# A change to a kernel

A Trainium2 kernel in raw Bass. Each change is traced through the code before it is run; then its result is given, and at the end why.

## The inputs

From the reference program:

~~~python
kernel_name = 'mk_flamingo_gated_d1_seqx_r4_4e5f4d'
~~~

The reference program's inputs, by name, type and shape:

~~~text
x: float32 [8, 256, 512]
ctx_2048: float32 [8, 256, 512]
mask_BxS2_bk0: bool [8, 256]
g_xattn: float32 [1]
g_ffn: float32 [1]
L0_ffn_w_router: float32 [8, 512]
L0_ffn_w_gate: float32 [8, 192, 512]
L0_ffn_w_up: float32 [8, 192, 512]
L0_ffn_w_down: float32 [8, 512, 192]
~~~

## The kernel

This version passes the check below.

~~~python
import concourse.bass as bass
from concourse import mybir
from concourse.alu_op_type import AluOpType as ALU
from contextlib import ExitStack
B, S, D = 8, 256, 512
T = B * S
E, I = 8, 192
NTK = 16
NT = 39
NTP = 40
KC = 4
DW = 520
ROWS = T + 128
NU = 5 * E
NST = 8
SPLIT = [0, 1, 1] + [2] * 19
NXT = 7
EPS = 1e-5
RB = 6
SCALE = float(D) ** -0.5
def flamingo(nc, x, ctxn, ctxt, mask, gates, wr, wgu, wd1, wd2, cst, cstb, out):
    fp32 = mybir.dt.float32
    f32r = mybir.dt.float32r
    bf16 = mybir.dt.bfloat16
    i32 = mybir.dt.int32
    u32 = mybir.dt.uint32
    ACT = mybir.ActivationFunctionType
    AX = mybir.AxisListType
    x2s = nc.dram_tensor("x2s", [ROWS, DW], fp32, kind="Internal").ap()
    ctx = ExitStack()
    with ctx:
        def sb(name, shape, dt=fp32, where=None):
            return (where or ctx).enter_context(nc.sbuf_tensor(name, shape, dt))
        def pb(name):
            return ctx.enter_context(nc.psum_tensor(name, [128, 512], fp32))
        def sem(name):
            return ctx.enter_context(nc.semaphore(name))
        WGh = sb("WGh", [128, E, KC, 2 * I], f32r)
        WGl = sb("WGl", [128, E, KC, 2 * I], f32r)
        WD1h = sb("WD1h", [128, E, D], f32r)
        WD1l = sb("WD1l", [128, E, D], f32r)
        WD2 = sb("WD2", [128, E, D], f32r)
        WGhf = WGh[:].rearrange("p e k c -> p (e k c)")
        WGlf = WGl[:].rearrange("p e k c -> p (e k c)")
        CS = sb("CS", [128, 446])
        ident = CS[:, 0:128]
        io128 = CS[:, 128:256]
        tv = CS[:, 256:272]
        io8 = CS[:, 272:304].rearrange("p (i k e) -> p i k e", i=2, k=2)
        lte = CS[:, 320:336].rearrange("p (a e) -> p a e", a=2)
        lq = CS[:, 336:337]
        eq = CS[:, 337:338]
        rcol = CS[:, 338:339]
        eps2 = CS[:, 340:341]
        mhalf = CS[:, 341:342]
        io40 = CS[:, 342:382]
        ones64 = CS[:, 382:446]
        CB = sb("CB", [128, 272], bf16)
        tri = CB[:, 0:128]
        onesb = CB[:, 128:256]
        idb = CB[0:B, 256:264]
        ebr = CB[0:1, 264:272]
        WR = sb("WR", [128, KC, E])
        rs1 = sb("rs1", [128, 16])
        rs2 = sb("rs2", [128, 16])
        nb1 = sb("nb1", [128, 16])
        nb2 = sb("nb2", [128, 16])
        mv1 = sb("mv1", [128, 16, 2])
        mv2 = sb("mv2", [128, 16, 2])
        st = sb("st", [128, 2, 6])
        nmx = sb("nmx", [128, 16])
        rsum = sb("rsum", [128, 16])
        rinv = sb("rinv", [128, 16])
        GB = sb("GB", [128, 10])
        comb = sb("comb", [128, 16, E])
        Rn = sb("Rn", [128, 9, E], bf16)
        Rt = sb("Rt", [128, E], bf16)
        MS = sb("MS", [128, 8, 2, E], bf16)
        IXI = sb("IXI", [128, NTP], i32)
        ER = sb("ER", [1, NTP], i32)
        a = ExitStack()
        X = sb("X", [128, NXT, D], where=a)
        CT = sb("CT", [128, 2, KC, S], where=a)
        CX = sb("CX", [128, 2, 2, D], where=a)
        XL = sb("XL", [128, D], where=a)
        XLT = sb("XLT", [128, 2, KC, 128], where=a)
        P = sb("P", [128, 2, S], where=a)
        PT = sb("PT", [128, 2, 2, 128], where=a)
        Y2 = sb("Y2", [128, 2, D], where=a)
        Y2T = sb("Y2T", [128, KC, 128], where=a)
        WS = sb("WS", [128, 2, 512], where=a)
        TA = sb("TA", [128, 4, 128], f32r, where=a)
        TB = sb("TB", [128, 4, 128], f32r, where=a)
        Z = Y2[:].rearrange("p i d -> p (i d)")[:, 0:DW]
        mrow = sb("mrow", [B, S], mybir.dt.uint8, where=a)
        mbf = P[0:B, 0, :]
        mb = sb("mb", [B, S], bf16, where=a)
        gr = sb("gr", [B, 2], where=a)
        gt = sb("gt", [B, 2], where=a)
        va = sb("va", [B, 1], where=a)
        gv = sb("gv", [B, 10], where=a)
        mx = sb("mx", [128, 2, 8], where=a)
        ix = sb("ix", [128, 2, 8], u32, where=a)
        dd = sb("dd", [128, 2, 1], where=a)
        e2 = sb("e2", [128, 2, 1], where=a)
        den = sb("den", [128, 2, 1], where=a)
        cc = sb("cc", [128, 2, 2], where=a)
        OH = sb("OH", [128, 2, 2, E], where=a)
        pc = sb("pc", [128, 2, 2, E], where=a)
        pr = sb("pr", [128, 2, 2, E], where=a)
        sl = sb("sl", [128, 2, 2], where=a)
        Qi = sb("Qi", [128, 2, 2], i32, where=a)
        rr = sb("rr", [128, 2, 2], where=a)
        nti = sb("nti", [128, E], i32, where=a)
        ntf = sb("ntf", [128, E], where=a)
        pn = sb("pn", [128, 2, E], where=a)
        sv = sb("sv", [128, 2], where=a)
        bad = sb("bad", [128, 1], where=a)
        jq = sb("jq", [128, 1], where=a)
        sel = sb("sel", [128, NTP], where=a)
        selE = sb("selE", [128, NTP, E], bf16, where=a)
        eq8 = lte[:, 1, :]
        Tsb = sb("Tsb", [128, 128], where=a)
        zz = P[:, 0, 0:NTP]
        a.close()
        b_ = ExitStack()
        NX = 6
        XG = sb("XG", [128, NX, DW], where=b_)
        XTh = sb("XTh", [128, 2, KC, 128], f32r, where=b_)
        XTl = sb("XTl", [128, 2, KC, 128], f32r, where=b_)
        SG = sb("SG", [128, 2, I], where=b_)
        H = sb("H", [128, 2, 256], where=b_)
        HTh = sb("HTh", [128, 2, 2, 128], f32r, where=b_)
        HTl = sb("HTl", [128, 2, 2, 128], f32r, where=b_)
        YT = sb("YT", [128, 3, D], where=b_)
        EJ = sb("EJ", [128, NTP, E], where=b_)
        cj8 = sb("cj8", [128, 2, E], where=b_)
        cj = sb("cj", [128, 4], where=b_)
        b_.close()
        A0, A1, S0, S1, PO, PL, PC, PTB = [pb(n) for n in ("A0", "A1", "S0", "S1", "PO", "PL", "PC", "PTB")]
        SC = [S0, S1]
        def LG(b):
            return PL if b < B - 1 else A0
        s_c = sem("s_c")
        s_m = sem("s_m")
        s_cb2 = sem("s_cb2")
        s_x = [sem(f"s_xb{i}") for i in range(NXT)]
        s_ct = [sem(f"s_ct{i}") for i in range(2)]
        s_cx = [sem(f"s_cx{i}") for i in range(2)]
        s_ws = [sem(f"s_ws{i}") for i in range(NST)]
        s_z = sem("s_z")
        s_zd = sem("s_zd")
        s_d = sem("s_d")
        s_gt = sem("s_gt")
        s_gv = sem("s_gv")
        s_gb = sem("s_gb")
        s_gbc = sem("s_gbc")
        s_mb = sem("s_mb")
        s_st1 = sem("s_st1")
        s_rs1 = sem("s_rs1")
        s_xl = sem("s_xl")
        s_nb1 = sem("s_nb1")
        s_nb2 = sem("s_nb2")
        s_t1 = sem("s_t1")
        s_xt = sem("s_xt")
        s_sc = sem("s_sc")
        s_mx = sem("s_mx")
        s_ex = sem("s_ex")
        s_tp = sem("s_tp")
        s_pt = sem("s_pt")
        s_pv = sem("s_pv")
        s_x2 = sem("s_x2")
        s_st2 = sem("s_st2")
        s_rs2 = sem("s_rs2")
        s_y2 = sem("s_y2")
        s_t2 = sem("s_t2")
        s_y2t = sem("s_y2t")
        s_rt = sem("s_rt")
        s_lc = sem("s_lc")
        s_dd = sem("s_dd")
        s_e2 = sem("s_e2")
        s_ms = sem("s_ms")
        s_rn = sem("s_rn")
        s_ms0 = sem("s_ms0")
        s_cum = sem("s_cum")
        s_cr = sem("s_cr")
        s_cb = sem("s_cb")
        s_oh = sem("s_oh")
        s_tab = sem("s_tab")
        s_wh = sem("s_wh")
        s_wl = sem("s_wl")
        s_so = [sem(f"s_so{i}") for i in range(4)]
        s_sy = [sem(f"s_sy{i}") for i in range(2)]
        s_scb = sem("s_scb")
        s_cnt = sem("s_cnt")
        s_tsb = sem("s_tsb")
        s_sel = sem("s_sel")
        s_ixp = sem("s_ixp")
        s_ixi = sem("s_ixi")
        s_erp = sem("s_erp")
        s_er = sem("s_er")
        s_ejp = sem("s_ejp")
        s_ej = sem("s_ej")
        s_g = [sem(f"s_g{i}") for i in range(NX)]
        s_tx = sem("s_tx")
        s_xh = sem("s_xh")
        s_xlo = sem("s_xlo")
        s_gu = sem("s_gu")
        s_sg = sem("s_sg")
        s_h = sem("s_h")
        s_th = sem("s_th")
        s_hh = sem("s_hh")
        s_hl = sem("s_hl")
        s_dn = sem("s_dn")
        s_cj = sem("s_cj")
        s_y = sem("s_y")
        s_add = sem("s_add")
        block = ctx.enter_context(nc.Block())
        def wunit(u):
            e, n = u // 5, u % 5
            if n < 3:
                c = slice(1536 * e + 512 * n, 1536 * e + 512 * n + 512)
                return wgu[3 * e + n], WGlf[:, c].bitcast(fp32), WGhf[:, c], WGlf[:, c]
            if n == 4:
                return wd2[e], WS[:, e % 2, :], WD2[:, e, :], WD2[64:128, e, :]
            return wd1[e], WD1l[:, e, :].bitcast(fp32), WD1h[:, e, :], WD1l[:, e, :]
        def units(s):
            return range(*[min(NU, sum(SPLIT[:max(0, n)])) for n in (s, s + 1)])
        STEPS = NTK + 9
        @block.sync
        def _(sp):
            def loadx(k):
                if k >= NXT:
                    sp.wait_ge(s_so[(k - NXT) % 4], 16 * ((k - NXT) // 4 + 1))
                    sp.wait_ge(s_y2, k - NXT + 1)
                sp.dma_start(X[:, k % NXT, :], x[k // 2][:, k % 2, :]).then_inc(s_x[k % NXT], 16)
            def loadct(b):
                if b >= 2:
                    sp.wait_ge(s_sc, 2 * (b - 1))
                sp.dma_start(CT[:, b % 2, :, :], ctxt[b]).then_inc(s_ct[b % 2], 16)
            def loadcx(b):
                if b >= 2:
                    sp.wait_ge(s_pv, 2 * (b - 1))
                sp.dma_start(CX[:, b % 2, :, :], ctxn[b]).then_inc(s_cx[b % 2], 16)
            def rows(to, k):
                return to[k // 2 * S:(k // 2 + 1) * S, :].rearrange("(p i) d -> p i d", i=2)[:, k % 2, :]
            def loadw(u):
                if u >= 10 and u % 5 == 4:
                    sp.wait_ge(s_wl, u - 9)
                sp.dma_start(wunit(u)[1], wunit(u)[0]).then_inc(s_ws[u % NST], 16)
            loadx(0)
            sp.dma_start(CS[:, :], cst).then_inc(s_c, 16)
            sp.dma_start(mrow[:], mask).then_inc(s_m, 16)
            sp.dma_start(gr[:, :], gates).then_inc(s_m, 16)
            sp.dma_start(CB[:, :], cstb).then_inc(s_cb2, 16)
            loadx(1)
            loadct(0)
            loadcx(0)
            loadx(2)
            sp.dma_start(WR[:, :, :], wr).then_inc(s_cb2, 16)
            loadx(3)
            loadct(1)
            loadcx(1)
            for u in units(1):
                loadw(u)
            for k in range(4, NXT):
                loadx(k)
            sp.wait_ge(s_z, 1)
            sp.dma_start(x2s[T:ROWS, :], Z).then_inc(s_zd, 16)
            sp.dma_start(out[T:ROWS, :], Z[:, 0:D]).then_inc(s_zd, 16)
            for s in range(STEPS + 2):
                if s % 2 == 1 and 2 <= (s + 1) // 2 < B:
                    loadct((s + 1) // 2)
                if s % 2 == 0 and 2 <= s // 2 < B:
                    loadcx(s // 2)
                if NXT <= s + 3 < NTK:
                    loadx(s + 3)
                for u in units(s + 2):
                    loadw(u)
                k = s - 4
                if 0 <= k < NTK:
                    sp.wait_ge(s_y2, k + 1)
                    sp.dma_start(rows(x2s, k)[:, 0:D], Y2[:, k % 2, :]).then_inc(s_sy[k % 2], 16)
                k = s - 3
                if 0 <= k < NTK:
                    sp.wait_ge(s_x2, k + 1)
                    sp.dma_start(rows(out, k), X[:, k % NXT, :]).then_inc(s_so[k % 4], 16)
                if s >= 9 and s % 2 == 1 and (s - 9) // 2 < B:
                    b = (s - 9) // 2
                    sp.wait_ge(s_cb, b + 1)
                    sp.dma_start(x2s[b * S:(b + 1) * S, D:DW].rearrange("(p i) d -> p i d", i=2),
                                 comb[:, 2 * b:2 * b + 2, :]).then_inc(s_scb, 16)
        @block.gpsimd
        def _(pool):
            pool.memset(Z, 0.0).then_inc(s_z, 1)
            pool.wait_ge(s_c, 16)
            last = [None]
            def settle():
                if last[0]:
                    pool.wait_ge(*last[0])
            def rstd(mv, k, rs, s_in, s_out):
                last[0] = (s_out, k + 1)
                pool.wait_ge(s_in, k + 1)
                pool.tensor_tensor(out=rs[:, k:k + 1], in0=mv[:, k, 1:2], in1=mhalf, op=ALU.pow).then_inc(s_out, 1)
            def lo(u):
                pool.wait_ge(s_wh, u + 1)
                _, raw, hi, low = wunit(u)
                half = u % 5 == 4
                p = slice(64, 128) if half else slice(0, 128)
                if half:
                    settle()
                pool.tensor_tensor(out=low, in0=raw[p], in1=hi[p].bitcast(fp32), op=ALU.subtract).then_inc(s_wl, 1)
                last[0] = (s_wl, u + 1)
                if half:
                    settle()
            rstd(mv1, 0, rs1, s_st1, s_rs1)
            rstd(mv1, 1, rs1, s_st1, s_rs1)
            for s in range(STEPS):
                if s != NTK + 2:
                    for u in units(s - 1)[0:1]:
                        lo(u)
                if 0 <= s - 3 < NTK:
                    rstd(mv2, s - 3, rs2, s_st2, s_rs2)
                for u in units(s - 1)[0 if s == NTK + 2 else 1:]:
                    lo(u)
                if s + 2 < NTK:
                    rstd(mv1, s + 2, rs1, s_st1, s_rs1)
            pool.wait_ge(s_ixi, 1)
            pool.wait_ge(s_zd, 32)
            pool.wait_ge(s_sy[0], 16 * 8)
            pool.wait_ge(s_sy[1], 16 * 8)
            pool.wait_ge(s_scb, 16 * 8)
            for i in range(4):
                pool.wait_ge(s_so[i], 16 * 4)
            def gather(j):
                if j >= NX:
                    pool.wait_ge(s_tx, j - NX + 1)
                    pool.wait_ge(s_cj, j - NX + 1)
                pool.indirect_dma_start(out=XG[:, j % NX, :], out_offset=None, in_=x2s,
                                        in_offset=bass.IndirectOffsetOnAxis(ap=IXI[:, j:j + 1], axis=0))\
                    .then_inc(s_g[j % NX], 16)
            for j in range(NX):
                gather(j)
            for j in range(NT):
                pool.wait_ge(s_y, j + 1)
                if j:
                    pool.wait_ge(s_add, 16 * j)
                pool.indirect_dma_start(out=out, out_offset=bass.IndirectOffsetOnAxis(ap=IXI[:, j:j + 1], axis=0),
                                        in_=YT[:, j % 3, :], in_offset=None, compute_op=ALU.add)\
                    .then_inc(s_add, 16)
                if j + NX < NT:
                    gather(j + NX)
            pool.wait_ge(s_add, 16 * NT)
        @block.scalar
        def _(act):
            act.wait_ge(s_m, 32)
            act.activation(gt[:, :], gr[:, :], ACT.Tanh).then_inc(s_gt, 1)
            def ev1(k):
                act.wait_ge(s_t1, k + 1)
                if k >= 2:
                    act.wait_ge(s_sc, k - 1)
                act.activation(XLT[:, k % 2, :, :], A0[:, :].rearrange("p (k c) -> p k c", k=KC), ACT.Copy)\
                    .then_inc(s_xt, 1)
            def exp(k):
                act.wait_ge(s_mx, k + 1)
                if k >= 2:
                    act.wait_ge(s_tp, k - 1)
                act.activation(P[:, k % 2, :], SC[k % 2][:, 0:S], ACT.Exp, bias=nmx[:, k:k + 1], scale=SCALE,
                               accum_out=rsum[:, k:k + 1]).then_inc(s_ex, 1)
            def evp(k):
                act.wait_ge(s_tp, k + 1)
                if k >= 2:
                    act.wait_ge(s_pv, k - 1)
                act.activation(PT[:, k % 2, :, :], SC[k % 2][:, 256:512].rearrange("p (k c) -> p k c", k=2),
                               ACT.Copy).then_inc(s_pt, 1)
            def ev2(k):
                act.wait_ge(s_t2, k + 1)
                if k >= 1:
                    act.wait_ge(s_rt, k)
                act.activation(Y2T[:, :, :], A1[:, :].rearrange("p (k c) -> p k c", k=KC), ACT.Copy)\
                    .then_inc(s_y2t, 1)
            def xln(k):
                act.wait_ge(s_nb1, k + 1)
                if k:
                    act.wait_ge(s_t1, k)
                act.activation(XL[:, :], X[:, k % NXT, :], ACT.Identity, bias=nb1[:, k:k + 1],
                               scale=rs1[:, k:k + 1]).then_inc(s_xl, 1)
            def x2ln(k):
                act.wait_ge(s_nb2, k + 1)
                if k == 0:
                    act.wait_ge(s_zd, 32)
                if k >= 2:
                    act.wait_ge(s_t2, k - 1)
                    act.wait_ge(s_sy[k % 2], 16 * (k // 2))
                act.activation(Y2[:, k % 2, :], X[:, k % NXT, :], ACT.Identity, bias=nb2[:, k:k + 1],
                               scale=rs2[:, k:k + 1]).then_inc(s_y2, 1)
            def hi(u):
                act.wait_ge(s_ws[u % NST], 16 * (u // NST + 1))
                act.activation(wunit(u)[2], wunit(u)[1], ACT.Copy).then_inc(s_wh, 1)
            xln(0)
            for s in range(STEPS):
                if 0 <= s - 4 < NTK:
                    ev2(s - 4)
                if s < NTK:
                    ev1(s)
                if s + 1 < NTK:
                    xln(s + 1)
                if 0 <= s - 2 < NTK:
                    evp(s - 2)
                if s >= 7 and s % 2 == 1 and (s - 7) // 2 < B:
                    b = (s - 7) // 2
                    act.wait_ge(s_dd, b + 1)
                    if b:
                        act.wait_ge(s_cb, b)
                    act.activation(e2[:, :, :], dd[:, :, :], ACT.Exp).then_inc(s_e2, 1)
                if 0 <= s - 3 < NTK:
                    x2ln(s - 3)
                if 0 <= s - 1 < NTK:
                    exp(s - 1)
                for u in units(s):
                    hi(u)
            act.activation(rsum[:, 0:1], rinv[:, 0:1], ACT.Silu)
            act.wait_ge(s_ejp, 1)
            act.wait_ge(s_ixi, 1)
            act.activation(EJ[:, :, :], PL[:, 0:NTP * E].rearrange("p (j e) -> p j e", e=E), ACT.Copy,
                           scale=GB[:, 8:9])\
                .then_inc(s_ej, 1)
            def xhi(j):
                act.wait_ge(s_tx, j + 1)
                if j >= 2:
                    act.wait_ge(s_gu, j - 1)
                act.activation(XTh[:, j % 2, :, :], (A0, A1)[j % 2][:, :].rearrange("p (k c) -> p k c", k=KC),
                               ACT.Copy).then_inc(s_xh, 1)
            def silu(j):
                act.wait_ge(s_gu, j + 1)
                if j >= 2:
                    act.wait_ge(s_h, j - 1)
                act.activation(SG[:, j % 2, :], SC[j % 2][:, 0:I], ACT.Silu).then_inc(s_sg, 1)
            def hhi(j):
                act.wait_ge(s_th, j + 1)
                if j >= 2:
                    act.wait_ge(s_dn, j - 1)
                act.activation(HTh[:, j % 2, :, :], (PC, PTB)[j % 2][:, 0:256].rearrange("p (k c) -> p k c", k=2),
                               ACT.Copy).then_inc(s_hh, 1)
            def yev(j):
                act.wait_ge(s_dn, j + 1)
                act.wait_ge(s_cj, j + 1)
                if j >= 3:
                    act.wait_ge(s_add, 16 * (j - 2))
                act.activation(YT[:, j % 3, :], (PO, PL)[j % 2][:, :], ACT.Copy, scale=cj[:, j % 4:j % 4 + 1])\
                    .then_inc(s_y, 1)
            xhi(0)
            for j in range(NT + 1):
                if j < NT:
                    silu(j)
                if j + 1 < NT:
                    xhi(j + 1)
                if j >= 1:
                    yev(j - 1)
                if j < NT:
                    hhi(j)
        @block.vector
        def _(dve):
            chain = [0]
            def link(ins):
                chain[0] += 1
                ins.then_inc(s_d, 1)
                dve.wait_ge(s_d, chain[0])
            dve.memset(MS[:, :, :, :], 0.0).then_inc(s_ms0, 1)
            dve.memset(Rn[:, 0, :], 0.0).then_inc(s_rn, 1)
            link(dve.memset(gv[:, :], 0.0))
            def mark(ins):
                chain[0] += 1
                ins.then_inc(s_d, 1)
                return chain[0]
            def need(n):
                dve.wait_ge(s_d, n)
            def stats(src, mv, k, s_out):
                n = mark(dve.bn_stats(st[:, k % 2, :], src))
                yield
                need(n)
                n = mark(dve.bn_aggr(mv[:, k, :], st[:, k % 2, :]))
                yield
                need(n)
                dve.tensor_scalar(mv[:, k, 1:2], mv[:, k, 1:2], EPS, None, ALU.add).then_inc(s_out, 1)
                yield
            def st1(k):
                dve.wait_ge(s_x[k % NXT], 16 * (k // NXT + 1))
                yield from stats(X[:, k % NXT, :], mv1, k, s_st1)
            def nbias(mv, rs, nb, k, s_in, s_out):
                dve.wait_ge(s_in, k + 1)
                dve.tensor_scalar(nb[:, k:k + 1], mv[:, k, 0:1], rs[:, k:k + 1], -1.0, ALU.mult, ALU.mult)\
                    .then_inc(s_out, 1)
                yield
            def rowmax(k):
                dve.wait_ge(s_sc, k + 1)
                n = mark(dve.reduce_max(nmx[:, k:k + 1], SC[k % 2][:, 0:S], AX.X))
                yield
                need(n)
                dve.tensor_scalar(nmx[:, k:k + 1], nmx[:, k:k + 1], -SCALE, None, ALU.mult).then_inc(s_mx, 1)
                yield
            done = {}
            def norm(k):
                if k == 0:
                    dve.wait_ge(s_gb, 1)
                    dve.tensor_copy(GB[:, :], PC[:, 0:10]).then_inc(s_gbc, 1)
                    dve.wait_ge(s_gbc, 1)
                dve.wait_ge(s_ex, k + 1)
                n = mark(dve.reciprocal(rinv[:, k:k + 1], rsum[:, k:k + 1]))
                yield
                need(n)
                n = mark(dve.tensor_tensor(rinv[:, k:k + 1], rinv[:, k:k + 1], GB[:, k // 2:k // 2 + 1], ALU.mult))
                done[k] = n
                yield
            def x2(k):
                need(done[k])
                dve.wait_ge(s_pv, k + 1)
                xt = X[:, k % NXT, :]
                dve.scalar_tensor_tensor(out=xt, in0=PO[:, :], scalar=rinv[:, k:k + 1], in1=xt,
                                         op0=ALU.mult, op1=ALU.add).then_inc(s_x2, 1)
                yield
                dve.wait_ge(s_x2, k + 1)
                yield from stats(xt, mv2, k, s_st2)
            def top2(b):
                dve.wait_ge(s_rt, 2 * b + 2)
                for i in range(2):
                    n = mark(dve.max(out=mx[:, i, :], in_=LG(b)[:, 8 * i:8 * i + 8]))
                    yield
                need(n)
                for i in range(2):
                    last = dve.max_index(out=ix[:, i, :], in_max=mx[:, i, :], in_values=LG(b)[:, 8 * i:8 * i + 8])
                    if i == 0:
                        yield
                last.then_inc(s_lc, 1)
                yield
                if b:
                    dve.wait_ge(s_e2, b)
                dve.tensor_tensor(dd[:, :, :], mx[:, :, 1:2], mx[:, :, 0:1], ALU.subtract).then_inc(s_dd, 1)
                yield
            def ranks(b):
                dve.wait_ge(s_lc, b + 1)
                n = mark(dve.tensor_tensor(OH[:, :, :, :], io8,
                                           ix[:, :, 0:2].unsqueeze(3).to_broadcast([128, 2, 2, E]), ALU.is_equal))
                yield
                need(n)
                dve.tensor_tensor(MS[:, b, :, :], OH[:, :, 0, :], OH[:, :, 1, :], ALU.add).then_inc(s_ms, 1)
                yield
                if b >= RB:
                    return
                dve.wait_ge(s_ms, b + 1)
                dve.wait_ge(s_rn, b + 1)
                n = mark(dve.tensor_tensor(Rt[:, :], Rn[:, b, :], MS[:, b, 0, :], ALU.add))
                yield
                need(n)
                dve.tensor_tensor(Rn[:, b + 1, :], Rt[:, :], MS[:, b, 1, :], ALU.add).then_inc(s_rn, 1)
                yield
            def slots(b):
                dve.wait_ge(s_cum, b + 1)
                dve.tensor_tensor(pr[:, :, :, :], OH[:, :, :, :],
                                  PC[:, 0:16].rearrange("p (i e) -> p i e", i=2).unsqueeze(2)
                                  .to_broadcast([128, 2, 2, E]), ALU.mult).then_inc(s_cr, 1)
                yield
                dve.wait_ge(s_cr, b + 1)
                n = mark(dve.reduce_sum(sl[:, :, :], pr[:, :, :, :], AX.X))
                yield
                need(n)
                n = mark(dve.tensor_scalar(Qi[:, :, :], sl[:, :, :], 1.0 / 128, -0.49609375, ALU.mult, ALU.add))
                yield
                need(n)
                n = mark(dve.scalar_tensor_tensor(out=rr[:, :, :], in0=Qi[:, :, :], scalar=-128.0, in1=sl[:, :, :],
                                                  op0=ALU.mult, op1=ALU.add))
                yield
                if b:
                    dve.wait_ge(s_tab, b)
                dve.tensor_tensor(TA[:, :, :], io128.unsqueeze(1).to_broadcast([128, 4, 128]),
                                  Qi[:, :, :].rearrange("p i k -> p (i k)").unsqueeze(2).to_broadcast([128, 4, 128]),
                                  ALU.is_equal)
                yield
                need(n)
                for i in range(2):
                    for k in range(2):
                        dve.tensor_scalar(TB[:, 2 * i + k, :], io128, rr[:, i, k:k + 1],
                                          tv[:, 2 * b + i:2 * b + i + 1], ALU.is_equal, ALU.mult).then_inc(s_oh, 1)
                        yield
            def coefs(b):
                dve.wait_ge(s_e2, b + 1)
                n = mark(dve.tensor_scalar(den[:, :, :], e2[:, :, :], 1.0, None, ALU.add))
                yield
                need(n)
                n = mark(dve.reciprocal(cc[:, :, 0:1], den[:, :, :]))
                yield
                need(n)
                n = mark(dve.tensor_tensor(cc[:, :, 1:2], cc[:, :, 0:1], e2[:, :, :], ALU.mult))
                yield
                need(n)
                n = mark(dve.tensor_tensor(pc[:, :, :, :], OH[:, :, :, :],
                                           cc[:, :, :].unsqueeze(3).to_broadcast([128, 2, 2, E]), ALU.mult))
                yield
                need(n)
                dve.tensor_tensor(comb[:, 2 * b:2 * b + 2, :], pc[:, :, 0, :], pc[:, :, 1, :], ALU.add)\
                    .then_inc(s_cb, 1)
                yield
            def tiles():
                dve.wait_ge(s_cnt, 1)
                n = mark(dve.tensor_scalar(nti[:, :], PL[:, 0:8], 1.0 / 128, 0.49609375, ALU.mult, ALU.add))
                yield
                need(n)
                n = mark(dve.tensor_copy(ntf[:, :], nti[:, :]))
                yield
                need(n)
                n = mark(dve.tensor_tensor(pn[:, :, :], lte, ntf[:, :].unsqueeze(1).to_broadcast([128, 2, E]),
                                           ALU.mult))
                yield
                need(n)
                n = mark(dve.reduce_sum(sv[:, :], pn[:, :, :], AX.X))
                yield
                need(n)
                n = mark(dve.tensor_scalar(bad[:, :], sv[:, 1:2], lq, 1000.0, ALU.is_le, ALU.mult))
                yield
                need(n)
                n = mark(dve.scalar_tensor_tensor(out=jq[:, :], in0=sv[:, 0:1], scalar=lq, in1=bad[:, :],
                                                  op0=ALU.add, op1=ALU.add))
                yield
                need(n)
                dve.tensor_scalar(sel[:, :], io40, jq[:, 0:1], None, ALU.is_equal).then_inc(s_sel, 1)
                yield
            def braid(p, q):
                for _ in p:
                    next(q, None)
                    yield
                yield from q
            def queue(*parts):
                for p in parts:
                    yield from p
            side = []
            def weave(main, every):
                def step():
                    while side:
                        if next(side[0], side) is not side:
                            return
                        side.pop(0)
                wait = 0
                for _ in main:
                    for _ in range(wait):
                        step()
                    wait = 2 if every else 1
                while every > 1 and side:
                    step()
            for _ in st1(0):
                pass
            dve.wait_ge(s_c, 16)
            dve.wait_ge(s_m, 32)
            link(dve.tensor_scalar(mbf, mrow[:, :], 1e30, -1e30, ALU.mult, ALU.add))
            for _ in nbias(mv1, rs1, nb1, 0, s_rs1, s_nb1):
                pass
            link(dve.tensor_reduce(va[:, :], mrow[:, :], AX.X, ALU.max))
            dve.tensor_scalar(mb[:, :], mbf, va[:, 0:1], None, ALU.mult).then_inc(s_mb, 1)
            dve.wait_ge(s_gt, 1)
            link(dve.tensor_scalar(gv[:, 0:8], ident[0:B, 0:B], va[:, 0:1], gt[:, 0:1], ALU.mult, ALU.mult))
            dve.tensor_scalar(gv[:, 8:9], ident[0:B, 0:1], gt[:, 1:2], None, ALU.mult).then_inc(s_gv, 1)
            for _ in queue(st1(1), nbias(mv1, rs1, nb1, 1, s_rs1, s_nb1)):
                pass
            for s in range(STEPS):
                main = []
                if 0 <= s - 3 < NTK:
                    main.append(x2(s - 3))
                if s + 2 < NTK:
                    main.append(st1(s + 2))
                if 0 <= s - 3 < NTK:
                    main.append(nbias(mv2, rs2, nb2, s - 3, s_rs2, s_nb2))
                if 0 <= s - 1 < NTK:
                    main.append(rowmax(s - 1))
                if s + 2 < NTK:
                    main.append(nbias(mv1, rs1, nb1, s + 2, s_rs1, s_nb1))
                if 0 <= s - 1 < NTK:
                    main.append(norm(s - 1))
                if s >= 6 and s % 2 == 0 and (s - 6) // 2 < B - 1:
                    side.append(top2((s - 6) // 2))
                if s >= 8 and s % 2 == 0 and (s - 8) // 2 < B and s != 2 * B + 4:
                    side.append(slots((s - 8) // 2))
                if s >= 6 and s % 2 == 0 and (s - 6) // 2 < B - 1:
                    side.append(ranks((s - 6) // 2))
                if s == 2 * B + 4:
                    side.append(braid(slots(B - 2), queue(top2(B - 1), braid(ranks(B - 1), coefs(B - 1)))))
                if s >= 7 and s % 2 == 1 and (s - 7) // 2 < B - 1:
                    side.append(coefs((s - 7) // 2))
                if s == 2 * B + 6:
                    side[:] = [braid(queue(*side), tiles())]
                weave(queue(*main), (s >= NTK) + (s >= NTK + 3))
            dve.wait_ge(s_sel, 1)
            dve.tensor_tensor(selE[:, :, :], sel[:, :].unsqueeze(2).to_broadcast([128, NTP, E]),
                              eq8.unsqueeze(1).to_broadcast([128, NTP, E]), ALU.mult).then_inc(s_sel, 1)
            dve.wait_ge(s_tab, B)
            dve.tensor_copy(Tsb[:, :], PTB[:, 0:128]).then_inc(s_sel, 1)
            dve.wait_ge(s_ixp, 1)
            link(dve.tensor_scalar(zz, PC[:, 0:NTP], 0.0, rcol, ALU.is_equal, ALU.mult))
            dve.scalar_tensor_tensor(out=IXI[:, :], in0=PC[:, 0:NTP], scalar=float(T), in1=zz,
                                     op0=ALU.add, op1=ALU.add).then_inc(s_ixi, 1)
            dve.wait_ge(s_erp, 1)
            dve.tensor_copy(ER[:, :], PO[0:1, 0:NTP]).then_inc(s_er, 1)
            dve.wait_ge(s_ej, 1)
            def xlo(j):
                dve.wait_ge(s_xh, j + 1)
                dve.tensor_tensor(XTl[:, j % 2, :, :], (A0, A1)[j % 2][:, :].rearrange("p (k c) -> p k c", k=KC),
                                  XTh[:, j % 2, :, :].bitcast(fp32), ALU.subtract).then_inc(s_xlo, 1)
            def mul(j):
                dve.wait_ge(s_sg, j + 1)
                if j >= 2:
                    dve.wait_ge(s_th, j - 1)
                dve.tensor_tensor(H[:, j % 2, 0:I], SG[:, j % 2, :], SC[j % 2][:, I:2 * I], ALU.mult)
                dve.tensor_tensor(H[:, j % 2, I:256], SG[:, j % 2, 128:I], SC[j % 2][:, I + 128:2 * I], ALU.mult)\
                    .then_inc(s_h, 1)
            def hlo(j):
                dve.wait_ge(s_hh, j + 1)
                dve.tensor_tensor(HTl[:, j % 2, :, :],
                                  (PC, PTB)[j % 2][:, 0:256].rearrange("p (k c) -> p k c", k=2),
                                  HTh[:, j % 2, :, :].bitcast(fp32), ALU.subtract).then_inc(s_hl, 1)
            def coef(j):
                if j >= 4:
                    dve.wait_ge(s_y, j - 3)
                link(dve.tensor_tensor(cj8[:, j % 2, :], XG[:, j % NX, D:DW], EJ[:, j, :], ALU.mult))
                dve.reduce_sum(cj[:, j % 4:j % 4 + 1], cj8[:, j % 2, :], AX.X).then_inc(s_cj, 1)
            xlo(0)
            for j in range(NT):
                mul(j)
                if j + 1 < NT:
                    xlo(j + 1)
                dve.wait_ge(s_g[j % NX], 16 * (j // NX + 1))
                coef(j)
                hlo(j)
        @block.tensor
        def _(pe):
            def warm(n, m=CB[:, 0:128]):
                for _ in range(n):
                    pe.matmul(S0[:, 0:128], m, m, start=True, stop=True)
            def t1(k):
                pe.wait_ge(s_xl, k + 1)
                if k:
                    pe.wait_ge(s_xt, k)
                for c in range(KC):
                    m = pe.transpose(A0[:, 128 * c:128 * c + 128], XL[:, 128 * c:128 * c + 128], ident)
                m.then_inc(s_t1, 1)
            def tp(k):
                pe.wait_ge(s_ex, k + 1)
                for c in range(2):
                    m = pe.transpose(SC[k % 2][:, 256 + 128 * c:384 + 128 * c],
                                     P[:, k % 2, 128 * c:128 * c + 128], ident)
                m.then_inc(s_tp, 1)
            def score(k):
                b = k // 2
                pe.wait_ge(s_xt, k + 1)
                pe.wait_ge(s_ct[b % 2], 16 * (b // 2 + 1))
                if k >= 2:
                    pe.wait_ge(s_pt, k - 1)
                pe.matmul(SC[k % 2][:, 0:S], idb[:, b:b + 1].to_broadcast([B, 128]), mb[:, :], start=True, stop=False)
                for c in range(KC):
                    m = pe.matmul(SC[k % 2][:, 0:S], XLT[:, k % 2, c, :], CT[:, b % 2, c, :],
                                  start=False, stop=(c == KC - 1))
                m.then_inc(s_sc, 1)
            def pv(k):
                b = k // 2
                pe.wait_ge(s_pt, k + 1)
                pe.wait_ge(s_cx[b % 2], 16 * (b // 2 + 1))
                if k:
                    pe.wait_ge(s_x2, k)
                for c in range(2):
                    m = pe.matmul(PO[:, :], PT[:, k % 2, c, :], CX[:, b % 2, c, :], start=(c == 0), stop=(c == 1))
                m.then_inc(s_pv, 1)
            def t2(k):
                pe.wait_ge(s_y2, k + 1)
                if k:
                    pe.wait_ge(s_y2t, k)
                for c in range(KC):
                    m = pe.transpose(A1[:, 128 * c:128 * c + 128], Y2[:, k % 2, 128 * c:128 * c + 128], ident)
                m.then_inc(s_t2, 1)
            def rt(k):
                pe.wait_ge(s_y2t, k + 1)
                b, i = k // 2, k % 2
                if b == B - 1:
                    pe.wait_ge(s_xt, NTK)
                elif i == 0 and b:
                    pe.wait_ge(s_lc, b)
                for c in range(KC):
                    m = pe.matmul(LG(b)[:, 8 * i:8 * i + 8], Y2T[:, c, :], WR[:, c, :], start=(c == 0), stop=(c == KC - 1))
                m.then_inc(s_rt, 1)
            def cum(b):
                pe.wait_ge(s_ms, b + 1)
                if b:
                    pe.wait_ge(s_cr, b)
                else:
                    pe.wait_ge(s_gbc, 1)
                pe.wait_ge(s_rn, min(b, RB) + 1)
                for i in range(2):
                    o = PC[:, 8 * i:8 * i + 8]
                    pe.matmul(o, tri, MS[:, b, i, :], start=True, stop=False)
                    pe.matmul(o, onesb[0:1, :], ebr, start=False, stop=False)
                    for t in range(2 * RB, 2 * b) if b > RB else ():
                        pe.matmul(o, onesb, MS[:, t // 2, t % 2, :], start=False, stop=False)
                    if i:
                        pe.matmul(o, onesb, MS[:, b, 0, :], start=False, stop=False)
                    m = pe.matmul(o, onesb, Rn[:, min(b, RB), :], start=False, stop=True)
                m.then_inc(s_cum, 1)
            def tab(b):
                for n in range(4):
                    pe.wait_ge(s_oh, 4 * b + n + 1)
                    m = pe.matmul(PTB[:, 0:128], TA[:, n, :], TB[:, n, :], start=(b == 0 and n == 0),
                                  stop=(b == B - 1 and n == 3))
                m.then_inc(s_tab, 1)
            zeros = MS[:, :, :, :].rearrange("p b i e -> p (b i e)")
            pe.wait_ge(s_ms0, 1)
            pe.wait_ge(s_c, 16)
            for s in range(STEPS):
                if s < NTK:
                    t1(s)
                if s == 0:
                    warm(20, zeros)
                if 0 <= s - 2 < NTK:
                    tp(s - 2)
                if s == 1:
                    pe.wait_ge(s_cb2, 32)
                    pe.wait_ge(s_mb, 1)
                if 0 <= s - 1 < NTK:
                    score(s - 1)
                if s == 1:
                    pe.wait_ge(s_gv, 1)
                    for h in range(2):
                        m = pe.matmul(PC[64 * h:64 * h + 64, 0:10], ones64[0:B, :], gv[:, :], start=True, stop=True)
                    m.then_inc(s_gb, 1)
                late = s >= NTK
                if late and 0 <= s - 2 < NTK:
                    pv(s - 2)
                if s == NTK + 2:
                    pe.wait_ge(s_pt, NTK)
                    warm(15)
                if 0 <= s - 4 < NTK:
                    rt(s - 4)
                if s == NTK + 3:
                    cum((s - 7) // 2)
                if not late and 0 <= s - 2 < NTK:
                    pv(s - 2)
                if 0 <= s - 3 < NTK:
                    t2(s - 3)
                if s >= 7 and s % 2 == 1 and (s - 7) // 2 < B and s != NTK + 3:
                    cum((s - 7) // 2)
                if s == 2 * B + 5:
                    pe.wait_ge(s_ms, B)
                    pe.wait_ge(s_lc, B - 1)
                    for t in range(2 * RB, 2 * B):
                        pe.matmul(PL[:, 0:8], onesb, MS[:, t // 2, t % 2, :], start=(t == 2 * RB), stop=False)
                    pe.matmul(PL[:, 0:8], onesb, Rn[:, RB, :], start=False, stop=True).then_inc(s_cnt, 1)
                if s >= 9 and s % 2 == 1 and (s - 9) // 2 < B:
                    if s == 2 * B + 7:
                        pe.wait_ge(s_sel, 1)
                        pe.wait_ge(s_x2, NTK)
                        pe.matmul(PO[0:1, 0:NTP], eq, sel[:, :], start=True, stop=True).then_inc(s_erp, 1)
                    tab((s - 9) // 2)
            pe.wait_ge(s_sel, 3)
            pe.matmul(PC[:, 0:NTP], Tsb[:, :], sel[:, :], start=True, stop=True).then_inc(s_ixp, 1)
            pe.matmul(PL[:, 0:NTP * E], onesb, selE[:, :, :].rearrange("p j e -> p (j e)"), start=True, stop=True)\
                .then_inc(s_ejp, 1)
            warm(32)
            pe.wait_ge(s_er, 1)
            pe.wait_ge(s_wl, NU)
            pe.wait_ge(s_ixi, 1)
            def expert(j):
                return pe.value_load(ER[0:1, j:j + 1], min_val=0, max_val=E - 1)
            def tx(j):
                pe.wait_ge(s_g[j % NX], 16 * (j // NX + 1))
                if j >= 2:
                    pe.wait_ge(s_xlo, j - 1)
                for c in range(KC):
                    m = pe.transpose((A0, A1)[j % 2][:, 128 * c:128 * c + 128],
                                     XG[:, j % NX, 128 * c:128 * c + 128], ident)
                m.then_inc(s_tx, 1)
            def gu(j, e):
                if j >= 2:
                    pe.wait_ge(s_h, j - 1)
                o = SC[j % 2][:, 0:2 * I]
                pe.wait_ge(s_xh, j + 1)
                for c in range(KC):
                    pe.matmul(o, XTh[:, j % 2, c, :], WGh[:, bass.ds(e, 1), c, :], start=(c == 0), stop=False)
                    pe.matmul(o, XTh[:, j % 2, c, :], WGl[:, bass.ds(e, 1), c, :], start=False, stop=False)
                pe.wait_ge(s_xlo, j + 1)
                for c in range(KC):
                    m = pe.matmul(o, XTl[:, j % 2, c, :], WGh[:, bass.ds(e, 1), c, :], start=False, stop=(c == KC - 1))
                m.then_inc(s_gu, 1)
            def th(j):
                pe.wait_ge(s_h, j + 1)
                if j >= 2:
                    pe.wait_ge(s_hl, j - 1)
                o = (PC, PTB)[j % 2]
                for c in range(2):
                    m = pe.transpose(o[:, 128 * c:128 * c + 128], H[:, j % 2, 128 * c:128 * c + 128], ident)
                m.then_inc(s_th, 1)
            def down(j, e):
                o = (PO, PL)[j % 2][:, :]
                if j >= 2:
                    pe.wait_ge(s_y, j - 1)
                elif j == 1:
                    pe.wait_ge(s_ej, 1)
                pe.wait_ge(s_hh, j + 1)
                pe.matmul(o, HTh[:, j % 2, 0, :], WD1h[:, bass.ds(e, 1), :], start=True, stop=False)
                pe.matmul(o, HTh[:, j % 2, 0, :], WD1l[:, bass.ds(e, 1), :], start=False, stop=False)
                pe.matmul(o, HTh[:, j % 2, 1, :], WD2[:, bass.ds(e, 1), :], start=False, stop=False)
                pe.wait_ge(s_hl, j + 1)
                pe.matmul(o, HTl[:, j % 2, 0, :], WD1h[:, bass.ds(e, 1), :], start=False, stop=False)
                pe.matmul(o, HTl[0:64, j % 2, 1, :], WD2[0:64, bass.ds(e, 1), :], start=False, stop=True)\
                    .then_inc(s_dn, 1)
            tx(0)
            prev, e = None, expert(0)
            for j in range(NT + 1):
                if j < NT:
                    gu(j, e)
                    nxt = expert(j + 1) if j + 1 < NT else None
                if j + 1 < NT:
                    tx(j + 1)
                if j >= 1:
                    down(j - 1, prev)
                if j < NT:
                    th(j)
                    prev, e = e, nxt
def _consts():
    import numpy as np
    c = np.zeros((128, 446), np.float32)
    p = np.arange(128)
    c[:, 0:128] = np.eye(128)
    c[:, 128:256] = p[None, :]
    for k in range(16):
        c[:, 256 + k] = (k // 2) * 256 + 2 * p + k % 2 - 2048
    c[:, 272:304] = np.tile(np.arange(8), 4)[None, :]
    c[:, 320:328] = np.arange(8)[None, :] < (p // 16)[:, None]
    c[:, 328:336] = np.arange(8)[None, :] == (p // 16)[:, None]
    c[:, 336] = p % 16
    c[:, 337] = p // 16
    c[:, 338] = p
    c[:, 341] = -0.5
    c[:, 342:382] = np.arange(40)[None, :]
    c[:, 382:446] = 1.0
    return c
def kernel(**inputs):
    import numpy as np
    import concourse.bacc as bacc
    from concourse.bass_utils import run_bass_kernel_spmd
    g = {k: np.asarray(v) for k, v in inputs.items()}
    x = np.ascontiguousarray(g["x"].reshape(B, 128, 2, D))
    ctx = g["ctx_2048"].reshape(B, 128, 2, D)
    ctxn = np.ascontiguousarray(ctx)
    ctxt = np.ascontiguousarray(ctx.reshape(B, 128, 2, KC, 128).transpose(0, 4, 3, 2, 1).reshape(B, 128, KC, S))
    mask = np.ascontiguousarray(g["mask_BxS2_bk0"].reshape(B, 128, 2).transpose(0, 2, 1))
    gates = np.concatenate([g["g_xattn"].reshape(1, 1), g["g_ffn"].reshape(1, 1)], axis=1)
    gates = np.ascontiguousarray(np.repeat(gates, B, axis=0))
    wr = np.ascontiguousarray(g["L0_ffn_w_router"].reshape(E, KC, 128).transpose(2, 1, 0))
    wgu = np.concatenate([g["L0_ffn_w_gate"], g["L0_ffn_w_up"]], axis=1)
    wgu = wgu.reshape(E, 2 * I, KC, 128).transpose(3, 0, 2, 1).reshape(128, 24, 512)
    wgu = np.ascontiguousarray(wgu.transpose(1, 0, 2))
    wd = g["L0_ffn_w_down"].transpose(0, 2, 1)
    wd1 = np.ascontiguousarray(wd[:, 0:128, :])
    wd2 = np.ascontiguousarray(np.concatenate([wd[:, 128:192, :], wd[:, 128:192, :]], axis=1))
    cb = np.zeros((128, 272), np.float32)
    cb[:, 0:128] = np.triu(np.ones((128, 128)), 1)
    cb[:, 128:256] = 1.0
    cb[0:8, 256:264] = np.eye(8)
    cb[0, 264:272] = np.arange(8) * 2048
    bf = mybir.dt.np(mybir.dt.bfloat16)
    arrays = {
        "x": x, "ctxn": ctxn, "ctxt": ctxt, "mask": mask.reshape(B, S), "gates": gates, "wr": wr,
        "wgu": wgu, "wd1": wd1, "wd2": wd2, "cst": _consts(), "cstb": cb.astype(bf),
    }
    nc = bacc.Bacc("TRN2", target_bir_lowering=False, num_devices=1)
    feed, args = {}, []
    for name, v in arrays.items():
        feed[f"in_{name}"] = v
        args.append(nc.dram_tensor(f"in_{name}", v.shape, mybir.dt.from_np(v.dtype), kind="ExternalInput").ap())
    args.append(nc.dram_tensor("out_0", (ROWS, D), mybir.dt.float32, kind="ExternalOutput").ap())
    flamingo(nc, *args)
    r = run_bass_kernel_spmd(nc, [feed], core_ids=[0])
    return r.results[0]["out_0"][0:T].reshape(B, S, D)
~~~

## The check

Each version is built for the chip and then run in the instruction-level simulator with its race detector on. The run must end, and the outputs must be finite and agree with the reference within bounds. A version can fail by a data race, a semaphore race, a deadlock, NaN or inf, wrong values, a read of memory that it has not written, or a refusal by the build. The simulator fills memory that was never written with NaN and refuses most reads of bytes that still belong to an earlier tile.

## Change 1, to the kernel above

~~~diff
--- before.py
+++ after.py
@@ -13,7 +13,9 @@
 ROWS = T + 128
 NU = 5 * E
 NST = 8
-SPLIT = [0, 1, 1] + [2] * 19
+SPLIT = [0, 1, 1] + [2] * 16 + [1]
+NUA = 5 * (E - 1)
+HOLD = [3, 5, 7, 9, 11]
 NXT = 7
 EPS = 1e-5
 RB = 6
@@ -225,7 +227,7 @@
                 return wd2[e], WS[:, e % 2, :], WD2[:, e, :], WD2[64:128, e, :]
             return wd1[e], WD1l[:, e, :].bitcast(fp32), WD1h[:, e, :], WD1l[:, e, :]
         def units(s):
-            return range(*[min(NU, sum(SPLIT[:max(0, n)])) for n in (s, s + 1)])
+            return range(*[min(NUA, sum(SPLIT[:max(0, n)])) for n in (s, s + 1)])
         STEPS = NTK + 9
         @block.sync
         def _(sp):
@@ -277,6 +279,9 @@
                     loadx(s + 3)
                 for u in units(s + 2):
                     loadw(u)
+                if s == NTK + 3:
+                    for u in range(NUA, NU):
+                        loadw(u)
                 k = s - 4
                 if 0 <= k < NTK:
                     sp.wait_ge(s_y2, k + 1)
@@ -350,6 +355,8 @@
                     .then_inc(s_add, 16)
                 if j + NX < NT:
                     gather(j + NX)
+                if j in HOLD:
+                    lo(NUA + HOLD.index(j))
             pool.wait_ge(s_add, 16 * NT)
         @block.scalar
         def _(act):
@@ -459,6 +466,8 @@
                     yev(j - 1)
                 if j < NT:
                     hhi(j)
+                if j + 1 in HOLD:
+                    hi(NUA + HOLD.index(j + 1))
         @block.vector
         def _(dve):
             chain = [0]
@@ -860,7 +869,7 @@
                 .then_inc(s_ejp, 1)
             warm(32)
             pe.wait_ge(s_er, 1)
-            pe.wait_ge(s_wl, NU)
+            pe.wait_ge(s_wl, NUA)
             pe.wait_ge(s_ixi, 1)
             def expert(j):
                 return pe.value_load(ER[0:1, j:j + 1], min_val=0, max_val=E - 1)
@@ -909,6 +918,8 @@
             tx(0)
             prev, e = None, expert(0)
             for j in range(NT + 1):
+                if j == NTK:
+                    pe.wait_ge(s_wl, NU)
                 if j < NT:
                     gu(j, e)
                     nxt = expert(j + 1) if j + 1 < NT else None
~~~

### Trace

1. The diff in order.
 - `SPLIT` becomes `[0, 1, 1] + [2] * 16 + [1]`. `NUA = 35` and `HOLD = [3, 5, 7, 9, 11]` are new.
 - `units` is capped at 35 instead of 40.
 - Sync: at `s == 19` it loads units 35..39, touching `WGl`, `WD1l`, `WS[:, 1]` and `s_ws`.
 - Pool: `lo(35..39)` runs in the scatter loop at j = 3, 5, 7, 9, 11 (`s_wh`, `s_wl`).
 - Scalar: `hi(35..39)` runs after `hhi(j)` at j = 2, 4, 6, 8, 10 (`s_ws`, `s_wh`).
 - PE: the first wait drops to `s_wl >= 35`, and `s_wl >= 40` is added at j = 16.

2. Does each unit appear exactly once? SPLIT sums to 0+1+1+32+1 = 35. `units(1)` is {0}, `units(2)` is {1}, `units(3)` is {2,3}, `units(18)` is {32,33}, `units(19)` is {34} and `units(20)` is empty. Sync loads unit 34 at s = 17, scalar converts it at s = 19 and Pool splits it at s = 20, below STEPS = 25. Units 35..39 come only from the new lines. At Pool s = 18 the whole of `units(17)` = {30,31} is taken by the second loop, so none is skipped. The slices `[0:1]` and `[1:]` of an empty range are harmless.

3. Which bytes do the deferred units touch? For e = 7 and n = 0..2, the columns are 1536*7 + 512*n, which is `WGl`/`WGh` of expert 7 only. Unit 38 is `WD1l[:, 7]`/`WD1h[:, 7]`. Unit 39 is staged in `WS[:, 1, :]` and lands in `WD2[:, 7, :]`. The weights live in `ctx`, but `WS` is a member of stack `a`, which closes before stack `b_` opens.

4. Could a phase-two tile overwrite `WS` before `hi(39)` and `lo(39)` read it? Bytes per partition from the base of `a`: X 14336, CT to 22528, CX to 30720, XL to 32768, XLT to 36864, P to 38912, PT to 40960, Y2 to 45056, Y2T to 47104, WS to 51200. The half used is 49152..51200. For `b_`: XG 12480, XTh to 16576, XTl to 20672, SG to 22208, H to 24256, HTh to 26304, HTl to 28352, YT to 34496, EJ to 35776, cj8 to 35840, cj to 35856. With both stacks starting at the same base, `b_` ends over 11 KB below WS. Small padding changes nothing, so the staging bytes survive.

5. Is the reuse of `WS[:, 1]` ordered? The previous user is unit 29 (e = 5); unit 34 uses `WS[:, 0]`. `loadw(39)` waits for `s_wl >= 30`, which needs `lo(29)`, itself behind `hi(29)`. Both readers are finished.

6. Load semaphores. Unit 35 uses `s_ws[3]` after 3, 11, 19, 27, and its wait is 16*5 = 80. Unit 39 uses `s_ws[7]` after 7, 15, 23, 31, also 80. These values match. The Trainium skill warns that two DMAs in flight on one semaphore can fill each other's count, so the spacing matters. Units 38 and 39 were loaded at sync s = 19 before the change too (2*21 - 4 = 38), behind the same waits `s_y2 >= 15` and `s_x2 >= 16`. Unit 35 moves from s = 17 and units 36, 37 from s = 18, all later. By then `s_y2 >= 15` places scalar in its step 17, past `hi(27)`, `hi(28)` and `hi(29)`. The distance on a semaphore is therefore never shorter than in the passing kernel. For 38 against 30 it is unchanged.

7. Counts of `s_wh` and `s_wl`. Scalar posts 35 increments in the first phase. `hi(35)` after `hhi(2)` makes 36, and `hi(39)` after `hhi(10)` makes 40. Pool `lo(35)` at j = 3 needs `s_wh >= 36`. It comes after `s_y >= 4`, and `yev(3)` runs in scalar iteration 4, behind `hi(35)`. Each later pair repeats this: `lo(39)` at j = 11 follows `s_y >= 12`, from scalar iteration 12, while `hi(39)` is in iteration 10. For u = 39, `settle()` waits for `s_wl >= 39`, posted by `lo(38)`, and then for 40 from its own operation. The helpers `lo` and `hi` are defined in the blocks that call them.

8. Can the new PE wait deadlock? Before j = 16, PE must see `s_wl = 40`. That needs `lo(39)`, hence `yev(11)`, hence `down(11)`, issued by PE in iteration 12. It also needs scatters up to j = 11. `hi(39)` needs only its load, issued by sync at s = 19 behind first-phase events. The gather for j + 6 is issued before `lo` in each Pool iteration. Gather 16 follows at Pool j = 10 and gather 17 at j = 11. No part of the chain waits for a PE event of iteration 16 or later.

9. Can a tile below 16 belong to expert 7 and read unfinished weights? Top-2 selection gives 2 * 2048 = 4096 slots, and a token chooses an expert at most once, so expert 7 holds at most 2048. The other seven hold at least 2048 slots, at least 16 tiles of 128. `lte` sums the tile counts of lower experts, so expert 7's first tile index is at least 16. In the extreme case it is exactly 16, and the wait precedes `gu(16, e)`. `down(15, prev)`, issued after that wait, belongs to tile 15.

10. What of unused tiles? A column of `sel` with no match sums to 0 in `ER`, which selects expert 0. That expert is complete under `s_wl >= 35`. Loading `expert(16)` in iteration 15 reads only `ER`, not weights.

11. Do PE reads at j < 16 conflict with scalar and Pool writes? The matmuls use `bass.ds(e, 1)` with e at most 6 there, while the writes are confined to index 7. The run-time addresses are disjoint. How a detector bounds a register-held slice is not on the page. With executed addresses there is no overlap.

12. Did the old wait on 40 cover anything else? `s_wl >= 35` still covers experts 0..6. The phase-two tiles over X, CT, CX, XL and XLT are written after `s_so`, `s_ejp`, `s_gu` or later PE events, none of which came from units 35..39. The late operations touch only `WS` and expert 7's weights.

13. Operand legality. `hi` is an SBUF Copy to f32r and `lo` is an SBUF subtract on GpSimd, in the forms already used; no PSUM is touched. Copy sits in every ScalarE table set, as the Trainium skill states, so placing it between Silu calls cannot select a wrong table.

14. Weighing: the riskiest new access is PE's dynamic read of expert weights while expert 7 is unfinished. It is closed by the bound of 16 tiles together with `if j == NTK: pe.wait_ge(s_wl, NU)`. The late read of `WS` is closed by the stack sums. The remaining doubt is a conservative treatment of dynamic slices. The version is expected to pass.

Verdict before the run: it passes the check (chance of passing: 88 in 100).

### Result

The version failed with a data race.

~~~text
RaceCondition: Serialization hazard (Pool instruction with Q7 core 4 reading SBUF partitions 64-79 then Pool instruction with Q7 core 0 reading SBUF partitions 64-79): the earlier instruction completes at semaphore $183 >= 48 and engine Pool has only waited for $183 >= 32 when the current instruction issues; two Q7 cores both reading, or both writing, the same 16 SBUF partitions at the same time can corrupt data and hang the Pool engine (seen on trn2 hardware). Make the Pool engine wait for the earlier instruction's completion before it issues the current one.
Earlier instruction:
I-543 :  PL DMACopy out=[dt.float32@XG_set+2080:[[3120, 128], [1, 520]]] in=[dt.float32@x2s_set:[[520, 2176], [1, 520]], dt.int32@IXI_set+16:[[40, 128], [1, 1]], R[Pool_last_index_541]] queue=qPoolDynamic mode=Copy oob_is_err=True cce_op=AluOpType.bypass single_packet=False ant_dge_precooked=False  update:S[s_g4]+=16
Current instruction:
I-556 :  PL TensorTensor wait:S[s_wl]>=39 out=[dt.float32r@WD2_set+265728:[[4096, 64], [1, 512]]] in=[dt.float32@WS_set+66048:[[1024, 64], [1, 512]], dt.float32@WD2_set+265728:[[4096, 64], [1, 512]]] op=AluOpType.subtract  update:S[s_wl]++1
~~~

## Trying a fix

The message sets gather(16), which reads IXI column 16 and raises s_g4 to 48, against lo(39), the subtract that waits for s_wl >= 39. The gather's core 4 reads IXI partitions 64-79. Unit 39 works on partitions 64-127, so its core 0 reads partitions 64-79. Pool issues gather(16) at j = 10 and lo(39) at j = 11; its waits reach only gather(10), which is s_g4 >= 32. The new line lo(NUA + HOLD.index(j)) set this off, since settle() covers only compute instructions. Gather(17) and scatter 11, issued just before lo(39), are open too. A repair must complete all 18 gathers, 48 on each s_g, and 12 scatters, s_add 192. Units 35..38 start at partition 0, so their cores match. Waiting there keeps unit 39 deferred.

~~~diff
--- before.py
+++ after.py
@@ -356,4 +356,8 @@
                 if j + NX < NT:
                     gather(j + NX)
+                if j == HOLD[-1]:
+                    for i in range(NX):
+                        pool.wait_ge(s_g[i], 16 * ((j + 2 * NX - i) // NX))
+                    pool.wait_ge(s_add, 16 * (j + 1))
                 if j in HOLD:
                     lo(NUA + HOLD.index(j))
~~~

At j = 11 the quotient (23 - i) // 6 is 3 for every i from 0 to 5, so each wait is for 48, and s_add waits for 192. Every gather and scatter issued so far is then complete, and the closing settle() still guards the next scatter. The waits need only DMAs already issued, so no cycle arises, and gather(18) comes afterwards. A further fault past this point, such as a later weight read, remains the smaller risk. Chance of passing: 90 in 100.

The patched version passed the check.

The run confirms that with these waits the check reports no race or deadlock; the patched version was not run on a chip. The patch cures the fault. The waits on `s_g[0]` and `s_g[1]` add no order, since `tx(13)` comes before `down(11)`. It gives up the overlap of `lo(39)` with gathers 16 and 17 and scatter 11. Not every repair must complete all 18 gathers and 12 scatters: placed at j = 11 after the wait for `s_add >= 176` and before scatter 11, `lo(39)` would not need to wait for scatter 11 or gather 17, which would then be issued after it and behind the closing `settle()`.

## Why change 1 failed

Completion of one Pool instruction does not hold back the next: the Trainium skill's page "GPSIMD Engine Reference" says that consecutive Pool instructions are no barrier between Q7 cores. Before the change, every half `lo` ran ahead of `for j in range(NX): gather(j)`, among compute instructions that `settle()` does cover. A chip would be exposed too: the hazard is real on trn2 and can corrupt data or hang Pool.

The trace in hindsight. Step 7 stopped short. Its counts are true, but it wrote that for u = 39 "`settle()` waits for `s_wl >= 39`, posted by `lo(38)`, and then for 40 from its own operation", and treated this as a count to satisfy. It never asked why only the half unit settles. Step 8 even noted that gather 17 is issued at j = 11, ahead of `lo`, but used it only for deadlock. Step 13 accepted the subtract as one of "the forms already used", without looking at its new Pool neighbours. Step 14 was false: it named the PE read of expert weights as the riskiest new access and a conservative treatment of dynamic slices as the only remaining doubt, while the fault lay between two Pool instructions.

The printed code showed the gap. `last[0]` is set only in `rstd` and `lo`, never beside an `indirect_dma_start`. The bracketing `if half: settle()` around a start at partition 64 was the sign that Pool neighbours matter.

To carry over. When a Pool compute instruction that starts at a partition other than 0 is moved among other Pool instructions, recount which Q7 core reads and which writes which 16 partitions. Check that Pool has waited for the completion of each earlier instruction, indirect DMA or compute, in which a different core reads, or writes, the same 16 partitions as the moved one does, and that a later one of that kind waits for the moved instruction in turn.
